# A change to a kernel

A Trainium2 kernel in Tile. Each change is traced through the code before it is run; then its result is given, and at the end why.

## The inputs

The reference program's inputs, by name, type and shape:

~~~text
L0_attn_u: float32 [4, 1024, 128]
L0_attn_A_log: float32 [128, 16]
L0_attn_W_x: float32 [96, 128]
L0_attn_W_dt: float32 [128, 64]
L0_attn_b_dt: float32 [128]
L0_attn_D_param: float32 [128]
L0_ffn_w_router: float32 [8, 128]
L0_ffn_w_up: float32 [8, 512, 128]
L0_ffn_b_up: float32 [8, 512]
L0_ffn_w_down: float32 [8, 128, 512]
L0_ffn_b_down: float32 [8, 128]
L1_attn_w_lin: float32 [496, 128]
L1_ffn_Wqkv: float32 [6, 128, 3072]
L1_ffn_q_scale: float32 [6, 64]
L1_ffn_k_scale: float32 [6, 64]
L1_ffn_Wo: float32 [6, 1024, 128]
L1_ffn_ln_g: float32 [6, 128]
L1_ffn_ln_b: float32 [6, 128]
L1_ffn_W1: float32 [6, 128, 682]
L1_ffn_b1: float32 [6, 682]
L1_ffn_W2: float32 [6, 341, 128]
L1_ffn_b2: float32 [6, 128]
~~~

## The kernel

This version passes the check below. Parts that the changes do not touch are left out, as marked.

~~~python
from contextlib import ExitStack
import numpy as np
import concourse.bass as bass
import concourse.tile as tile
from concourse import mybir
# ... lines 6 to 11 stand in the diff
PSUM = bass.MemoryType.PSUM
P = 128
NB, SEQ, D = 4, 1024, 128
NT = NB * SEQ
NTILE = NT // P
TPB = SEQ // P
BLK = 512
NBLK = NT // BLK
STATE, RANK = 16, 64
NEXP, UP = 8, 512
NUC = UP // P
# ... lines 23 to 52 stand in the diff
        return ps1.tile([P, 512], F32, tag="ps1", name=name)
    def banks(name):
        return ps2.tile([P, 2, 512], F32, tag="ps2", name=name)
    def layernorm(dst, src, n):
        st = small.tile([P, n, 6], F32, tag="st", name="st")
        mv = small.tile([P, n, 2], F32, tag="mv", name="mv")
        rs = small.tile([P, n], F32, tag="rs", name="rs")
        for g in range(n):
# ... lines 61 to 67 stand in the diff
            )
    def transpose4(name, pieces):
        ps = bank(name)
        v = ps.rearrange("p (g f) -> p g f", g=4)
        for g, piece in enumerate(pieces):
            p, m = piece.shape
            nc.tensor.transpose(v[:m, g, :p], piece, ident[:p, :p])
        return v
    def outer_norm_T(pool, dst, name):
        for blk in range(NBLK):
            xn = pool.tile([P, 4, D], F32, tag="xn", name=f"{name}_xn")
            layernorm(xn, x[:, 4 * blk : 4 * blk + 4, :], 4)
            ps = transpose4(f"{name}_T", [xn[:, g, :] for g in range(4)])
            nc.scalar.copy(dst(blk), ps.rearrange("p g f -> p (g f)"))
    def add_normed(pool, blk, yT, name):
        ps = transpose4(f"{name}_b", [yT[:, g * P : (g + 1) * P] for g in range(4)])
        yn = pool.tile([P, 4, D], F32, tag="xn", name=f"{name}_yn")
# ... lines 85 to 100 stand in the diff
    with tc.tile_pool(name="m1", bufs=1) as one, tc.tile_pool(name="m2", bufs=2) as two, tc.tile_pool(
        name="m3", bufs=3
    ) as three:
        wx = one.tile([P, RANK + 2 * STATE], F32, name="wx")
        wdt = one.tile([RANK, D], F32, name="wdt")
        bdt = one.tile([P, 1], F32, name="bdt")
        dpar = one.tile([P, 1], F32, name="dpar")
        a_neg = one.tile([P, STATE], F32, name="a_neg")
        for t, k in ((wx, "W_xT"), (wdt, "W_dtT"), (bdt, "b_dt"), (dpar, "D_param"), (a_neg, "A_log")):
            dma(out=t, in_=io[k])
        nc.scalar.activation(a_neg, a_neg, AF.Exp)
        nc.vector.tensor_scalar(a_neg, a_neg, -1.0, None, ALU.mult)
        wrep = one.tile([P, 2 * STATE, P], F32, name="wrep")
        nc.vector.tensor_copy(wrep, wx[:, RANK:, None].to_broadcast([P, 2 * STATE, P]))
        uT = one.tile([P, NT], F32, name="uT")
        dt = one.tile([P, NT], F32, name="dt")
        ex = one.tile([P, NT], F32, name="ex")
        outer_norm_T(two, lambda blk: uT[:, blk * BLK : (blk + 1) * BLK], "m")
        for blk in range(NBLK):
            sl = slice(blk * BLK, (blk + 1) * BLK)
            pr = bank("pr")
            nc.tensor.matmul(pr[:RANK, :], wx[:, :RANK], uT[:, sl], start=True, stop=True)
            dtr = two.tile([RANK, BLK], F32, name="dtr")
            nc.scalar.copy(dtr, pr[:RANK, :])
            pz = bank("pz")
            nc.tensor.matmul(pz, wdt, dtr, start=True, stop=True)
            za = two.tile([P, BLK], F32, name="za")
            nc.scalar.activation(za, pz, AF.Abs, bias=bdt)
            nc.scalar.activation(ex[:, sl], za, AF.Exp, scale=-1.0)
            nc.vector.tensor_scalar(dt[:, sl], pz, bdt, 0.0, ALU.add, ALU.max)
        for b in range(NB):
            sl = slice(b * SEQ, (b + 1) * SEQ)
            w = two.tile([P, SEQ], F32, name="w")
            lw = two.tile([P, SEQ], F32, name="lw")
            nc.vector.tensor_scalar(w, ex[:, sl], 1.0, None, ALU.add)
            nc.scalar.activation(lw, w, AF.Ln)
            nc.vector.scalar_tensor_tensor(w, w, -1.0, ex[:, sl], ALU.add, ALU.subtract)
            nc.gpsimd.tensor_tensor(out=lw, in0=lw, in1=w, op=ALU.subtract)
            nc.gpsimd.tensor_tensor(out=dt[:, sl], in0=dt[:, sl], in1=lw, op=ALU.add)
        for b in range(NB):
            sl = slice(b * SEQ, (b + 1) * SEQ)
            dtu = two.tile([P, SEQ], F32, name="dtu")
            nc.gpsimd.tensor_tensor(out=dtu, in0=dt[:, sl], in1=uT[:, sl], op=ALU.mult)
            y = two.tile([P, SEQ], F32, name="y")
            def spread(n, name):
                ps = banks(name)
                for j in range(2):
                    nc.tensor.matmul(
                        ps[:, j, :],
                        wrep[:, n, :],
                        uT[:, b * SEQ + j * BLK : b * SEQ + (j + 1) * BLK],
# ... lines 152 to 154 left out
                return ps.rearrange("p j f -> p (j f)")
            for n in range(STATE):
                ab = three.tile([P, SEQ], F32, name="ab")
                nc.scalar.activation(ab, dt[:, sl], AF.Exp, scale=a_neg[:, n : n + 1])
                h = three.tile([P, SEQ], F32, name="h")
                db = three.tile([P, SEQ], F32, name="db")
                nc.vector.tensor_tensor(out=db, in0=spread(n, "bsel"), in1=dtu, op=ALU.mult)
                nc.vector.tensor_tensor_scan(h, ab, db, 0.0, ALU.mult, ALU.add)
                hc = y if n == 0 else db
                nc.vector.tensor_tensor(out=hc, in0=spread(STATE + n, "csel"), in1=h, op=ALU.mult)
                if n:
                    nc.gpsimd.tensor_tensor(out=y, in0=y, in1=hc, op=ALU.add)
            nc.vector.scalar_tensor_tensor(y, uT[:, sl], dpar, y, ALU.mult, ALU.add)
            for j in range(2):
                add_normed(two, 2 * b + j, y[:, j * BLK : (j + 1) * BLK], "m")
def moe(tc, io, banks, bank, outer_norm_T, add_normed, transpose4, ident):
    nc = tc.nc
    dma = nc.sync.dma_start
    with tc.tile_pool(name="e1", bufs=1) as one, tc.tile_pool(name="e2", bufs=2) as two, tc.tile_pool(
        name="e3", bufs=4
    ) as four:
        wr = one.tile([P, NEXP], F32, name="wr")
        bup = one.tile([P, NEXP, NUC], F32, name="bup")
        bdn = one.tile([NEXP, D], F32, name="bdn")
        wup = one.tile([P, NEXP, UP], F32, name="wup")
        wdn = one.tile([P, NEXP, NUC, D], F32, name="wdn")
        for t, k in ((wr, "w_rT"), (bup, "b_upT"), (bdn, "b_dn")):
            dma(out=t, in_=io[k])
        for e in range(NEXP):
            dma(out=wup[:, e, :], in_=io["w_upT"][:, e, :])
            dma(out=wdn[:, e, :, :], in_=io["w_dnT"][:, e, :, :])
        xT = one.tile([P, NT], F32, name="xT")
        outer_norm_T(two, lambda blk: xT[:, blk * BLK : (blk + 1) * BLK], "e")
        pl = bank("pl")[:, : NTILE * NEXP].rearrange("p (t e) -> p t e", e=NEXP)
        for t in range(NTILE):
            nc.tensor.matmul(pl[:, t, :], xT[:, t * P : (t + 1) * P], wr, start=True, stop=True)
        lg = one.tile([P, NTILE, NEXP], F32, name="lg")
        nc.vector.tensor_copy(lg, pl)
        rank = one.tile([P, NEXP], F32, name="rank")
        for e in range(NEXP):
            nc.gpsimd.memset(rank[:, e : e + 1], float(NEXP - e))
        full = [P, NTILE, NEXP]
        gates = one.tile(full, F32, name="gates")
        top = one.tile([P, 2, NTILE], F32, name="top")
        best = one.tile([P, NTILE], F32, name="best")
        hot = [one.tile(full, F32, name=f"hot{i}") for i in range(2)]
        for i in range(2):
            nc.vector.tensor_reduce(out=top[:, i, :], in_=lg, op=ALU.max, axis=AX.X)
            nc.vector.tensor_tensor(
                out=hot[i], in0=lg, in1=top[:, i, :, None].to_broadcast(full), op=ALU.is_equal
            )
            nc.vector.tensor_tensor(
                out=hot[i], in0=hot[i], in1=rank[:, None, :].to_broadcast(full), op=ALU.mult
            )
            nc.vector.tensor_reduce(out=best, in_=hot[i], op=ALU.max, axis=AX.X)
            nc.vector.tensor_tensor(
                out=hot[i],
                in0=rank[:, None, :].to_broadcast(full),
# ... lines 213 to 215 left out
            if i == 0:
                nc.vector.tensor_scalar(gates, hot[0], -2.0 * 1.5e38, 1.5e38, ALU.mult, ALU.add)
                nc.vector.tensor_scalar(gates, gates, 2.0, None, ALU.mult)
                nc.vector.tensor_tensor(out=lg, in0=lg, in1=gates, op=ALU.min)
        ed = one.tile([P, NTILE], F32, name="ed")
        wgt = one.tile([P, 2, NTILE], F32, name="wgt")
        nc.vector.tensor_tensor(out=ed, in0=top[:, 1, :], in1=top[:, 0, :], op=ALU.subtract)
        nc.scalar.activation(ed, ed, AF.Exp)
        nc.vector.tensor_scalar(best, ed, 1.0, None, ALU.add)
        nc.vector.reciprocal(wgt[:, 0, :], best)
        nc.vector.tensor_tensor(out=wgt[:, 1, :], in0=ed, in1=wgt[:, 0, :], op=ALU.mult)
        for i in range(2):
            nc.vector.tensor_tensor(
                out=hot[i], in0=hot[i], in1=wgt[:, i, :, None].to_broadcast(full), op=ALU.mult
            )
        nc.vector.tensor_tensor(out=gates, in0=hot[0], in1=hot[1], op=ALU.add)
        gT = one.tile([NEXP, NT], F32, name="gT")
        for q in range(NBLK):
            ps = transpose4("gTp", [gates[:, 4 * q + g, :] for g in range(4)])
            nc.scalar.copy(
                gT[:, q * BLK : (q + 1) * BLK], ps[:NEXP].rearrange("p g f -> p (g f)")
            )
        sel = one.tile([NEXP, NEXP, P], F32, name="sel")
        nc.vector.tensor_copy(sel, ident[:NEXP, :NEXP, None].to_broadcast([NEXP, NEXP, P]))
        for blk in range(NBLK):
            sl = slice(blk * BLK, (blk + 1) * BLK)
            py = banks("py")[:, 0, :]
            nc.tensor.matmul(py, bdn, gT[:, sl], start=True, stop=False)
            def down(e, uc, hg):
                last = e == NEXP - 1 and uc == NUC - 1
                nc.tensor.matmul(py, wdn[:, e, uc, :], hg, start=False, stop=last)
            waiting = []
            for e in range(NEXP):
                pg = bank("pg")
                nc.tensor.matmul(pg, sel[:, e, :], gT[:, sl], start=True, stop=True)
                gb = two.tile([P, BLK], F32, name="gb")
                nc.scalar.copy(gb, pg)
                for uc in range(NUC):
                    pu = bank("pu")
                    nc.tensor.matmul(
                        pu, wup[:, e, uc * P : (uc + 1) * P], xT[:, sl], start=True, stop=True
                    )
                    hg = four.tile([P, BLK], F32, name="hg")
                    nc.scalar.activation(hg, pu, AF.Gelu, bias=bup[:, e, uc : uc + 1])
                    nc.vector.tensor_tensor(out=hg, in0=hg, in1=gb, op=ALU.mult)
                    waiting.append((e, uc, hg))
                    if len(waiting) > 2:
                        down(*waiting.pop(0))
            for w in waiting:
                down(*w)
            yT = two.tile([P, BLK], F32, name="yT")
            nc.scalar.copy(yT, py)
            add_normed(two, blk, yT, "e")
def dynconv(tc, io, banks, bank, outer_norm_T, add_normed, ident):
    nc = tc.nc
    dma = nc.sync.dma_start
    with tc.tile_pool(name="c1", bufs=1) as one, tc.tile_pool(name="c2", bufs=2) as two:
        wl = one.tile([P, CH * CK], F32, name="wl")
        dma(out=wl, in_=io["w_linT"])
        row = PADL + SEQ
        xp = one.tile([P, NB, row], F32, name="xp")
        nc.gpsimd.memset(xp[:, :, :PADL], 0.0)
        outer_norm_T(
            two,
            lambda blk: xp[:, blk // 2, PADL + (blk % 2) * BLK : PADL + (blk % 2 + 1) * BLK],
            "c",
        )
        for blk in range(NBLK):
            b = blk // 2
            yT = two.tile([P, BLK], F32, name="yT")
            for g in range(4):
                t0 = (blk % 2) * BLK + g * P
                pw = bank("pw")
                nc.tensor.matmul(
                    pw[:, : CH * CK], xp[:, b, PADL + t0 : PADL + t0 + P], wl, start=True, stop=True
                )
                pv = pw[:, : CH * CK].rearrange("p (h k) -> p h k", k=CK)
                mx = two.tile([P, CH], F32, name="mx")
                nc.vector.tensor_reduce(out=mx, in_=pv, op=ALU.max, axis=AX.X)
                ew = two.tile([P, CH, CK], F32, name="ew")
                nc.vector.tensor_tensor(
                    out=ew, in0=pv, in1=mx[:, :, None].to_broadcast([P, CH, CK]), op=ALU.subtract
                )
                nc.scalar.activation(ew, ew, AF.Exp)
                sm = two.tile([P, CH], F32, name="sm")
                nc.vector.tensor_reduce(out=sm, in_=ew, op=ALU.add, axis=AX.X)
                nc.vector.reciprocal(sm, sm)
                nc.vector.tensor_tensor(
                    out=ew, in0=ew, in1=sm[:, :, None].to_broadcast([P, CH, CK]), op=ALU.mult
                )
                wr = two.tile([P, CK, CH, CR], F32, name="wr")
                for r in range(CR):
                    eng = nc.gpsimd if r % 4 == 0 else nc.scalar
                    copy = eng.tensor_copy if r % 4 == 0 else eng.copy
                    copy(wr[:, :, :, r], ew.rearrange("p h k -> p k h"))
                pr = two.tile([P, CK, P], F32, name="pr")
                for k0 in range(0, CK, 8):
                    n = min(8, CK - k0)
                    pb = banks("pb").rearrange("p j (k f) -> p (j k) f", f=P)
                    for k in range(n):
                        nc.tensor.transpose(
                            pb[:, k, :], wr[:, k0 + k].rearrange("p h r -> p (h r)"), ident
                        )
                    nc.vector.tensor_tensor(
                        out=pr[:, k0 : k0 + n, :],
                        in0=pb[:, :n, :],
                        in1=window(xp[:, b, :], t0 + k0, n, P),
                        op=ALU.mult,
                    )
                nc.vector.tensor_reduce(
                    out=yT[:, g * P : (g + 1) * P],
                    in_=pr.rearrange("p k f -> p f k"),
                    op=ALU.add,
# ... lines 329 to 584 stand in the diff
    inv_freq = (f(1.0) / f(10000.0) ** (half / f(DH))).astype(f)
    t = np.arange(SEQ, dtype=f)
    fr = t[:, None] * inv_freq[None, :]
    base = (half + f(0.4 * DH)) / f(1.4 * DH)
    sc = base[None, :] ** ((t - f(SEQ // 2)) / f(WIN // 2))[:, None]
    cos, sin = np.cos(fr), np.sin(fr)
    rows = []
    for s in (f(8.0) * sc, f(1.0) / sc):
        rows.append(np.concatenate([cos * s, cos * s], -1))
        rows.append(np.concatenate([-sin * s, sin * s], -1))
# ... lines 595 to 605 stand in the diff
    swap = lambda a: np.concatenate([a[:, DH // 2 :], a[:, : DH // 2]], -1)
    return {
        "u": c(i["L0_attn_u"]),
        "A_log": c(i["L0_attn_A_log"]),
        "W_xT": c(i["L0_attn_W_x"].T),
        "W_dtT": c(i["L0_attn_W_dt"].T),
        "b_dt": c(i["L0_attn_b_dt"][:, None]),
        "D_param": c(i["L0_attn_D_param"][:, None]),
        "w_rT": c(i["L0_ffn_w_router"].T),
        "w_upT": c(i["L0_ffn_w_up"].transpose(2, 0, 1)),
        "b_upT": c(i["L0_ffn_b_up"].reshape(NEXP, NUC, P).transpose(2, 0, 1)),
# ... lines 617 to 623 stand in the diff
        "ln_bT": c(i["L1_ffn_ln_b"].T),
        "W1": c(i["L1_ffn_W1"]),
        "b1T": c(i["L1_ffn_b1"].T),
        "W2": c(i["L1_ffn_W2"]),
        "b2T": c(i["L1_ffn_b2"].T),
        "rot": rotary(),
        "mask": band(),
    }
def kernel(**inputs):
    import concourse.bacc as bacc
    from concourse.bass_utils import run_bass_kernel_spmd
    nc = bacc.Bacc("TRN2", target_bir_lowering=False, num_devices=1)
    given = layouts({k: np.asarray(v) for k, v in inputs.items()})
    arrays = {f"in_{k}": a for k, a in given.items()}
    io = {
        k: nc.dram_tensor(f"in_{k}", a.shape, mybir.dt.from_np(a.dtype), kind="ExternalInput").ap()
        for k, a in given.items()
    }
    out = nc.dram_tensor("out_0", (NB, SEQ, D), F32, kind="ExternalOutput").ap()
    with tile.TileContext(nc) as tc:
        sandwich(tc, io, out)
    r = run_bass_kernel_spmd(nc, [arrays], core_ids=[0])
    return r.results[0]["out_0"]
~~~

## The check

Each version is built for the chip and then run in the instruction-level simulator with its race detector on. The run must end, and the outputs must be finite and agree with the reference within bounds. A version can fail by a data race, a semaphore race, a deadlock, NaN or inf, wrong values, a read of memory that it has not written, or a refusal by the build. The simulator fills memory that was never written with NaN and refuses most reads of bytes that still belong to an earlier tile. Tile gives a tile its slot at its first write; tiles of one tag take their slots in the order in which the code first writes them, while other ready work may be reordered; a deadlock over slots is found when the kernel is built. The race detector takes semaphore waits and drains, with what follows from them, as order. Queue order serves between TensorE's matmuls and transposes, except in the row-tile case below; on another engine it does not order a compute instruction's write after an earlier compute instruction's read, whatever the distance. It also counts as data races, when nothing orders them, two engines on one PSUM bank and 32-partition quadrant, reads included; two matmuls from different row tiles of one tiling mode into one bank and quadrant; and two Pool instructions in which different Q7 cores both read or both write the same 16 partitions, the cores being counted from each operand's start partition. A wait on an engine's compute instruction covers its earlier compute instructions. Most reads of SBUF or PSUM bytes last written under another tensor's name are refused, padding included.

## Change 1, to the kernel above

~~~diff
--- before.py
+++ after.py
@@ -6,6 +6,7 @@
 from concourse.masks import make_identity
 from concourse._compat import with_exitstack
 F32 = mybir.dt.float32
+BF16 = mybir.dt.bfloat16
 AF = mybir.ActivationFunctionType
 ALU = mybir.AluOpType
 AX = mybir.AxisListType
@@ -23,30 +24,33 @@
 CH, CK, CR = 16, 31, 8
 PADL = CK - 1
 DEPTH, HEADS, DH, WIN = 6, 16, 64, 32
+PRE = 3 * WIN
 INNER = HEADS * DH
 DI = 341
-KC = 96
 EPS = 1e-5
-BIG = 3.0e38
+BIG = 1.0e30
 DI_CHUNKS = [(0, 128), (128, 128), (256, 85)]
 def window(ap, first, n_outer, n_inner):
     base = ap[:, first : first + 1]
     return bass.AP(base.tensor, base.offset, [list(base.ap[0]), [1, n_outer], [1, n_inner]])
 @with_exitstack
-def sandwich(ctx: ExitStack, tc: tile.TileContext, io: dict, out: bass.AP, stages=(1, 2, 3, 4)):
+def sandwich(ctx: ExitStack, tc: tile.TileContext, io: dict, out: bass.AP):
     nc = tc.nc
     dma = nc.sync.dma_start
     const = ctx.enter_context(tc.tile_pool(name="const", bufs=1))
     small = ctx.enter_context(tc.tile_pool(name="small", bufs=4))
-    ps1 = ctx.enter_context(tc.tile_pool(name="ps1", bufs=4, space=PSUM))
-    ps2 = ctx.enter_context(tc.tile_pool(name="ps2", bufs=2, space=PSUM))
+    front = ctx.enter_context(ExitStack())
+    ps1 = front.enter_context(tc.tile_pool(name="ps1", bufs=4, space=PSUM))
+    ps2 = front.enter_context(tc.tile_pool(name="ps2", bufs=2, space=PSUM))
     ident = const.tile([P, P], F32, name="ident")
     make_identity(nc, ident)
-    mhalf = const.tile([P, HEADS], F32, name="mhalf")
+    mhalf = const.tile([P, 2, HEADS], F32, name="mhalf")
     nc.gpsimd.memset(mhalf, -0.5)
-    x = const.tile([P, NTILE, D], F32, name="x")
+    x = front.enter_context(tc.tile_pool(name="xp", bufs=1)).tile([P, NTILE, D], F32, name="x")
     xin = io["u"].rearrange("b (t p) d -> p (b t) d", p=P)
     xout = out.rearrange("b (t p) d -> p (b t) d", p=P)
+    dram = ctx.enter_context(tc.tile_pool(name="dram", bufs=1, space=bass.MemoryType.DRAM))
+    kept = [dram.tile([P, 4, D], F32, name=f"kept{blk}") for blk in range(NBLK)]
     for b in range(NB):
         dma(out=x[:, b * TPB : (b + 1) * TPB, :], in_=xin[:, b * TPB : (b + 1) * TPB, :])
     def bank(name):
@@ -61,7 +65,7 @@
             nc.vector.bn_stats(out=st[:, g, :], in_=src[:, g, :])
             nc.vector.bn_aggr(out=mv[:, g, :], in_=st[:, g, :])
         nc.vector.tensor_scalar(rs, mv[:, :, 1], EPS, None, ALU.add)
-        nc.gpsimd.tensor_tensor(out=rs, in0=rs, in1=mhalf[:, :n], op=ALU.pow)
+        nc.gpsimd.tensor_tensor(out=rs, in0=rs, in1=mhalf[:, 0, :n], op=ALU.pow)
         for g in range(n):
             nc.vector.tensor_scalar(
                 dst[:, g, :], src[:, g, :], mv[:, g, 0:1], rs[:, g : g + 1], ALU.subtract, ALU.mult
@@ -85,16 +89,13 @@
         layernorm(yn, ps, 4)
         xs = x[:, 4 * blk : 4 * blk + 4, :]
         nc.gpsimd.tensor_tensor(out=xs, in0=xs, in1=yn, op=ALU.add)
-    if 1 in stages:
-        mamba(tc, io, banks, bank, outer_norm_T, add_normed)
-    if 2 in stages:
-        moe(tc, io, banks, bank, outer_norm_T, add_normed, transpose4, ident)
-    if 3 in stages:
-        dynconv(tc, io, banks, bank, outer_norm_T, add_normed, ident)
-    if 4 in stages:
-        transformer(tc, io, banks, bank, outer_norm_T, add_normed, transpose4, layernorm, small, mhalf)
-    for b in range(NB):
-        dma(out=xout[:, b * TPB : (b + 1) * TPB, :], in_=x[:, b * TPB : (b + 1) * TPB, :])
+    mamba(tc, io, banks, bank, outer_norm_T, add_normed)
+    moe(tc, io, banks, bank, outer_norm_T, add_normed, transpose4, ident)
+    dynconv(tc, io, banks, bank, outer_norm_T, add_normed, ident)
+    for blk in range(NBLK):
+        dma(out=kept[blk], in_=x[:, 4 * blk : 4 * blk + 4, :])
+    front.close()
+    transformer(tc, io, small, ident, mhalf, kept, xout, layernorm)
 def mamba(tc, io, banks, bank, outer_norm_T, add_normed):
     nc = tc.nc
     dma = nc.sync.dma_start
@@ -329,256 +330,336 @@
                     axis=AX.X,
                 )
             add_normed(two, blk, yT, "c")
-def transformer(tc, io, banks, bank, outer_norm_T, add_normed, transpose4, layernorm, small, mhalf):
+def transformer(tc, io, small, ident, mhalf, kept, xout, layernorm):
     nc = tc.nc
     dma = nc.sync.dma_start
-    with tc.tile_pool(name="t1", bufs=1) as one, tc.tile_pool(name="t2", bufs=2) as two:
-        hT = one.tile([P, NB, SEQ], F32, name="hT")
-        outer_norm_T(two, lambda blk: hT[:, blk // 2, (blk % 2) * BLK : (blk % 2 + 1) * BLK], "t")
-        tab = one.tile([P, 4, TPB, DH], F32, name="tab")
-        scl = one.tile([P, DEPTH, 4, DH], F32, name="scl")
-        mask = one.tile([P, 2, KC], F32, name="mask")
+    HALF = P // 2
+    with tc.tile_pool(name="t1", bufs=1) as one, tc.tile_pool(name="t2", bufs=2) as two, tc.tile_pool(
+        name="t3", bufs=3
+    ) as three, tc.tile_pool(name="q1", bufs=2, space=PSUM) as q1, tc.tile_pool(
+        name="q2", bufs=3, space=PSUM
+    ) as q2:
+        def bank(name):
+            return q1.tile([P, 512], F32, tag="q1", name=name)
+        def banks(name):
+            return q2.tile([P, 2, 512], F32, tag="q2", name=name)
+        COLS = PRE + SEQ + 2 * WIN + 2
+        hs = [one.tile([P, NB, COLS], F32, name=f"hs{k}") for k in range(2)]
+        for k in range(2):
+            nc.gpsimd.memset(hs[k][:, :, : PRE + 1], 0.0)
+            nc.gpsimd.memset(hs[k][:, :, PRE + SEQ :], 0.0)
+        def halves(k, b, c0, n):
+            return [
+                (slice(0, HALF), hs[k][:HALF, b, PRE + c0 : PRE + c0 + n]),
+                (slice(HALF, P), hs[k][HALF:, b, PRE + c0 + 1 : PRE + c0 + 1 + n]),
+            ]
+        mask = one.tile([P, 2, 64], BF16, name="mask")
+        identb = one.tile([P, P], BF16, name="identb")
+        nc.vector.tensor_copy(identb, ident)
         lng = one.tile([P, DEPTH], F32, name="lng")
         lnb = one.tile([P, DEPTH], F32, name="lnb")
         b1 = one.tile([P, 2, 3, DEPTH], F32, name="b1")
         b2 = one.tile([P, DEPTH], F32, name="b2")
-        for t, k in ((tab, "rot"), (mask, "mask"), (lng, "ln_gT"), (lnb, "ln_bT"), (b2, "b2T")):
+        maskf = one.tile([P, 2, 64], F32, name="maskf")
+        for t, k in ((maskf, "mask"), (lng, "ln_gT"), (lnb, "ln_bT"), (b2, "b2T")):
             dma(out=t, in_=io[k])
-        dma(
-            out=scl.rearrange("p l s d -> p (l s d)"),
-            in_=io["qk_scale"].rearrange("l s d -> (l s d)").partition_broadcast(P),
-        )
+        nc.vector.tensor_copy(mask, maskf)
         for g in range(2):
             for k, (c0, m) in enumerate(DI_CHUNKS):
                 dma(out=b1[:m, g, k, :], in_=io["b1T"][g * DI + c0 : g * DI + c0 + m, :])
+        def transpose4(name, pieces):
+            ps = bank(name)
+            v = ps.rearrange("p (g f) -> p g f", g=4)
+            for g, piece in enumerate(pieces):
+                nc.tensor.transpose(v[:, g, :], piece, ident)
+            return v
+        for blk in range(NBLK):
+            xn = two.tile([P, 4, D], F32, tag="xn", name="t_xn")
+            xs = two.tile([P, 4, D], F32, tag="ge", name="t_x")
+            dma(out=xs, in_=kept[blk])
+            layernorm(xn, xs, 4)
+            ps = transpose4("t_T", [xn[:, g, :] for g in range(4)])
+            flat = ps.rearrange("p g f -> p (g f)")
+            for rows, dst in halves(0, blk // 2, (blk % 2) * BLK, BLK):
+                nc.scalar.copy(dst, flat[rows])
         def weights(l):
-            wqkv = two.tile([P, 3 * INNER], F32, tag="wqkv", name=f"wqkv{l}")
-            wo = two.tile([P, INNER // P, D], F32, tag="wo", name=f"wo{l}")
+            wqk = two.tile([P, 2 * INNER], F32, tag="wqk", name=f"wqk{l}")
+            wvwo = two.tile([P, 2, INNER // P, D], F32, tag="zT", name=f"wvwo{l}")
+            wv, wo = wvwo[:, 0], wvwo[:, 1]
+            wvo = two.tile([P, 2, INNER // P, D], F32, tag="wvo", name=f"wvo{l}")
             w1 = two.tile([P, 2 * DI], F32, tag="w1", name=f"w1_{l}")
             w2 = two.tile([P, 3, D], F32, tag="w2", name=f"w2_{l}")
-            for s in range(3):
+            for s in range(2):
                 dma(
-                    out=wqkv[:, s * INNER : (s + 1) * INNER],
+                    out=wqk[:, s * INNER : (s + 1) * INNER],
                     in_=io["Wqkv"][l, :, s * INNER : (s + 1) * INNER],
                 )
+            dma(out=wv, in_=io["WvT"][l])
             dma(out=wo, in_=io["Wo"][l].rearrange("(k p) d -> p k d", p=P))
             dma(out=w1, in_=io["W1"][l])
             dma(out=w2[:, :2, :], in_=io["W2"][l, : 2 * P].rearrange("(k p) d -> p k d", p=P))
             dma(out=w2[: DI - 2 * P, 2, :], in_=io["W2"][l, 2 * P :])
+            for j in range(2):
+                ps = banks("vo")
+                for a in range(4):
+                    for e in range(2):
+                        rows = slice(e * 64, (e + 1) * 64)
+                        nc.tensor.matmul(
+                            ps[:, e, a * P : (a + 1) * P],
+                            wv[rows, 4 * j + a, :],
+                            wo[rows, 4 * j + a, :],
+                            start=True,
+                            stop=True,
+                        )
+                nc.scalar.copy(
+                    wvo[:, :, 4 * j : 4 * j + 4, :].rearrange("p e a d -> p e (a d)"), ps
+                )
             rot = two.tile([P, 4, TPB, DH], F32, tag="rot", name=f"rot{l}")
+            scl = two.tile([P, 4, DH], F32, tag="scl", name=f"scl{l}")
+            dma(out=rot, in_=io["rot"])
+            dma(
+                out=scl.rearrange("p s d -> p (s d)"),
+                in_=io["qk_scale"][l].rearrange("s d -> (s d)").partition_broadcast(P),
+            )
             for s in range(4):
                 nc.gpsimd.tensor_tensor(
                     out=rot[:, s],
-                    in0=tab[:, s],
-                    in1=scl[:, l, s, None, :].to_broadcast([P, TPB, DH]),
+                    in0=rot[:, s],
+                    in1=scl[:, s, None, :].to_broadcast([P, TPB, DH]),
                     op=ALU.mult,
                 )
-            return wqkv, wo, w1, w2, rot
-        def shifted(b):
-            xs = two.tile([P, WIN + SEQ], F32, tag="xs", name="xs")
-            half = P // 2
-            nc.gpsimd.memset(xs[:, : WIN + 1], 0.0)
-            nc.scalar.copy(xs[:half, WIN:], hT[:half, b, :])
-            nc.gpsimd.tensor_copy(xs[half:, WIN + 1 :], hT[half:, b, : SEQ - 1])
-            return xs
-        def project(xs, t, w):
-            wqkv, rot = w[0], w[4]
-            lhs = xs[:, WIN + t * P : WIN + (t + 1) * P]
+            return wqk, wvo, w1, w2, rot
+        full = [P, HEADS, DH]
+        half = [P, HEADS, DH // 2]
+        def project(b, t, w):
+            wqk, rot = w[0], w[4]
+            lhs = hs[0][:, b, PRE + t * P : PRE + (t + 1) * P]
             rs = []
+            ss = small.tile([P, 2, HEADS], F32, tag="ss", name="ss")
             for s in range(2):
                 ps = banks("qk")
                 for j in range(2):
                     nc.tensor.matmul(
                         ps[:, j, :],
                         lhs,
-                        wqkv[:, s * INNER + j * 512 : s * INNER + (j + 1) * 512],
+                        wqk[:, s * INNER + j * 512 : s * INNER + (j + 1) * 512],
                         start=True,
                         stop=True,
                     )
                 pv = ps.rearrange("p j (h d) -> p (j h) d", d=DH)
-                sq = two.tile([P, HEADS, DH], F32, tag="sq", name="sq")
+                sq = three.tile(full, F32, tag="sq", name="sq")
                 nc.scalar.activation(sq, pv, AF.Square)
-                ss = small.tile([P, HEADS], F32, tag="ss", name="ss")
-                nc.vector.tensor_reduce(out=ss, in_=sq, op=ALU.add, axis=AX.X)
-                nc.vector.tensor_scalar(ss, ss, 1e-24, None, ALU.max)
-                nc.gpsimd.tensor_tensor(out=ss, in0=ss, in1=mhalf, op=ALU.pow)
-                r = two.tile([P, HEADS, DH], F32, tag="r", name="r")
-                full = [P, HEADS, DH]
-                half = [P, HEADS, DH // 2]
+                nc.vector.tensor_reduce(out=ss[:, s, :], in_=sq, op=ALU.add, axis=AX.X)
+                r = two.tile(full, F32, tag=f"r{s}", name="r")
+                rb = three.tile(full, F32, tag="sq", name="rb")
                 cos, sin = rot[:, 2 * s, t, None, :], rot[:, 2 * s + 1, t, None, :]
                 nc.vector.tensor_tensor(out=r, in0=pv, in1=cos.to_broadcast(full), op=ALU.mult)
                 for lo, hi in ((0, DH // 2), (DH // 2, 0)):
                     nc.vector.tensor_tensor(
-                        out=sq[:, :, lo : lo + DH // 2],
+                        out=rb[:, :, lo : lo + DH // 2],
                         in0=pv[:, :, hi : hi + DH // 2],
                         in1=sin[:, :, lo : lo + DH // 2].to_broadcast(half),
                         op=ALU.mult,
                     )
-                nc.vector.tensor_tensor(out=r, in0=r, in1=sq, op=ALU.add)
+                nc.gpsimd.tensor_tensor(out=r, in0=r, in1=rb, op=ALU.add)
+                rs.append(r)
+            nc.vector.tensor_scalar(ss, ss, 1e-24, None, ALU.max)
+            nc.gpsimd.tensor_tensor(out=ss, in0=ss, in1=mhalf, op=ALU.pow)
+            for s in range(2):
                 nc.gpsimd.tensor_tensor(
-                    out=r, in0=r, in1=ss[:, :, None].to_broadcast(full), op=ALU.mult
-                )
-                rs.append(r)
-            v = two.tile([KC, 2, INNER], F32, tag="v", name="v")
-            for c in range(2):
-                for j in range(2):
-                    pv = bank("pv")
-                    nc.tensor.matmul(
-                        pv[:KC, :],
-                        xs[:, t * P + c * 64 : t * P + c * 64 + KC],
-                        wqkv[:, 2 * INNER + j * 512 : 2 * INNER + (j + 1) * 512],
-                        start=True,
-                        stop=True,
-                    )
-                    nc.scalar.copy(v[:, c, j * 512 : (j + 1) * 512], pv[:KC, :])
-            return rs, v
+                    out=rs[s], in0=rs[s], in1=ss[:, s, :, None].to_broadcast(full), op=ALU.mult
+                )
+            return rs
         def turn(rs, prev_k):
             qT = two.tile([P, 8, P], F32, tag="qT", name="qT")
             kT = two.tile([P, 8, WIN + P], F32, tag="kT", name="kT")
             for r, dst in zip(rs, (qT, kT[:, :, WIN:])):
                 rp = r.rearrange("p (a e) d -> p a (e d)", e=2)
-                for j in range(2):
-                    pt = transpose4("qkT", [rp[:, 4 * j + g, :] for g in range(4)])
-                    nc.scalar.copy(dst[:, 4 * j : 4 * j + 4, :], pt)
+                pt = banks("qkT").rearrange("p j (a f) -> p (j a) f", f=P)
+                for a in range(8):
+                    nc.tensor.transpose(pt[:, a, :], rp[:, a, :], ident)
+                nc.scalar.copy(dst, pt)
             if prev_k is None:
                 nc.gpsimd.memset(kT[:, :, :WIN], 0.0)
             else:
                 nc.gpsimd.tensor_copy(kT[:, :, :WIN], prev_k[:, :, P:])
             return qT, kT
         def scores(t, qT, kT):
-            ats = []
-            for g in range(2):
-                ps = banks("sim")
-                sv = ps[:, :, : 4 * KC].rearrange("p e (a k) -> p e a k", k=KC)
-                for a in range(4):
+            ps = banks("sim")
+            sv = ps.rearrange("p e (a k) -> p e a k", k=2 * WIN)
+            m = mask[:, 0 if t == 0 else 1, None, :].to_broadcast([P, 8, 2 * WIN])
+            for e in range(2):
+                nc.tensor.matmul(sv[:, e], identb, m, start=True, stop=False, skip_group_check=True)
+            for a in range(8):
+                for c in range(4):
                     for e in range(2):
-                        for c in range(2):
-                            nc.tensor.matmul(
-                                sv[c * 64 : (c + 1) * 64, e, a, :],
-                                qT[e * 64 : (e + 1) * 64, 4 * g + a, c * 64 : (c + 1) * 64],
-                                kT[e * 64 : (e + 1) * 64, 4 * g + a, c * 64 : c * 64 + KC],
-                                start=True,
-                                stop=True,
-                            )
-                full = [P, 8, KC]
-                at = two.tile(full, F32, tag="at", name="at", bufs=3)
-                m = mask[:, 0 if t == 0 else 1, None, :]
-                for e in range(2):
-                    nc.vector.tensor_tensor(
-                        out=at[:, 4 * e : 4 * e + 4, :],
-                        in0=sv[:, e],
-                        in1=m.to_broadcast([P, 4, KC]),
-                        op=ALU.min,
-                    )
-                mx = small.tile([P, 8], F32, tag="mx", name="mx")
-                nc.vector.tensor_reduce(out=mx, in_=at, op=ALU.max, axis=AX.X)
-                nc.vector.tensor_tensor(
-                    out=at, in0=at, in1=mx[:, :, None].to_broadcast(full), op=ALU.subtract
-                )
-                nc.scalar.activation(at, at, AF.Exp)
-                sm = small.tile([P, 8], F32, tag="sm", name="sm")
-                nc.vector.tensor_reduce(out=sm, in_=at, op=ALU.add, axis=AX.X)
-                nc.vector.reciprocal(sm, sm)
-                nc.gpsimd.tensor_tensor(
-                    out=at, in0=at, in1=sm[:, :, None].to_broadcast(full), op=ALU.mult
-                )
-                ats.append(at)
-            return ats
-        def mix(b, t, w, ats, v):
-            wo = w[1]
-            oT = two.tile([P, 8, P], F32, tag="oT", name="oT")
-            for g in range(2):
-                aT = two.tile([KC, 8, P], F32, tag="aT", name="aT")
-                for e in range(2):
-                    pt = transpose4("aTp", [ats[g][:, 4 * e + a, :] for a in range(4)])
-                    nc.scalar.copy(aT[:, 4 * e : 4 * e + 4, :], pt[:KC])
-                po = bank("po").rearrange("p (a i) -> p a i", i=P)
-                for a in range(4):
+                        rows = slice(e * 64, (e + 1) * 64)
+                        cols = slice(c * WIN, (c + 1) * WIN)
+                        nc.tensor.matmul(
+                            sv[cols, e, a, :],
+                            qT[rows, a, cols],
+                            kT[rows, a, c * WIN : (c + 2) * WIN],
+                            start=False,
+                            stop=True,
+                            skip_group_check=True,
+                        )
+            mx = small.tile([P, 2, 8], F32, tag="mx", name="mx")
+            nc.vector.tensor_reduce(
+                out=mx.rearrange("p e a -> p (e a)"),
+                in_=ps.rearrange("p e (a k) -> p (e a) k", k=2 * WIN),
+                op=ALU.max,
+                axis=AX.X,
+            )
+            at = three.tile([P, 8, 2, 2 * WIN], F32, tag="at", name="at")
+            nc.vector.tensor_tensor(
+                out=at.rearrange("p a e k -> p e a k"),
+                in0=sv,
+                in1=mx[:, :, :, None].to_broadcast([P, 2, 8, 2 * WIN]),
+                op=ALU.subtract,
+            )
+            av = at.rearrange("p a e k -> p (a e) k")
+            nc.scalar.activation(av, av, AF.Exp)
+            sm = small.tile([P, HEADS], F32, tag="sm", name="sm")
+            nc.vector.tensor_reduce(out=sm, in_=av, op=ALU.add, axis=AX.X)
+            nc.vector.reciprocal(sm, sm)
+            nc.gpsimd.tensor_tensor(
+                out=av, in0=av, in1=sm[:, :, None].to_broadcast([P, HEADS, 2 * WIN]), op=ALU.mult
+            )
+            return at
+        def windows(b, t, chunks):
+            px = bank("px").rearrange("p (c f) -> p c f", f=P)
+            for i, c in enumerate(chunks):
+                c0 = PRE + t * P + (c - 1) * WIN
+                nc.tensor.transpose(px[:, i, :], hs[0][:, b, c0 : c0 + P], ident)
+            xw = three.tile([P, 4, P], F32, tag="xw", name="xw")
+            n = len(chunks)
+            nc.scalar.copy(xw[:, 4 - n :, :], px[:, :n, :])
+            return xw
+        def mix(b, t, w, at, before):
+            wvo = w[1]
+            xw = windows(b, t, range(4))
+            if before is None:
+                before = windows(b, t, (-2, -1))
+            pt = banks("aTp").rearrange("p j (a f) -> p (j a) f", f=P)
+            for a in range(8):
+                nc.tensor.transpose(pt[:, a, :], at[:, a].rearrange("p e k -> p (e k)"), ident)
+            aT = two.tile([P, 8, P], F32, tag="aT", name="aT")
+            nc.scalar.copy(aT, pt)
+            zT = two.tile([P, 2, 4, 8, WIN], F32, tag="zT", name="zT")
+            for j in range(2):
+                pz = banks("z").rearrange("p e (c a q) -> p e c a q", c=2, a=8)
+                for i in range(2):
+                    c = 2 * j + i
                     for e in range(2):
-                        head = 8 * g + 2 * a + e
-                        for c in range(2):
-                            nc.tensor.matmul(
-                                po[e * 64 : (e + 1) * 64, a, c * 64 : (c + 1) * 64],
-                                v[:, c, head * DH : (head + 1) * DH],
-                                aT[:, 4 * e + a, c * 64 : (c + 1) * 64],
-                                start=True,
-                                stop=True,
-                            )
-                nc.scalar.copy(oT[:, 4 * g : 4 * g + 4, :], po)
+                        rows = slice(e * 64, (e + 1) * 64)
+                        nc.tensor.matmul(
+                            pz[:, e, i],
+                            (xw if e == 0 else xw if c > 1 else before)[rows, (c + 2 * e) % 4, :],
+                            aT[rows, :, c * WIN : (c + 1) * WIN],
+                            start=True,
+                            stop=True,
+                        )
+                nc.scalar.copy(
+                    zT[:, :, 2 * j : 2 * j + 2].rearrange("p e c a q -> p e (c a q)"),
+                    pz.rearrange("p e c a q -> p e (c a q)"),
+                )
             py = bank("py")
             for a in range(8):
-                nc.tensor.matmul(py[:, :P], wo[:, a, :], oT[:, a, :], start=a == 0, stop=a == 7)
-            dst = hT[:, b, t * P : (t + 1) * P]
-            nc.vector.tensor_tensor(out=dst, in0=py[:, :P], in1=dst, op=ALU.add)
-        def attention(b, w, between):
-            xs = shifted(b)
-            rs, v = project(xs, 0, w)
-            qT, kT = turn(rs, None)
-            for t in range(TPB):
-                ats = scores(t, qT, kT)
-                this_v = v
-                if t + 1 < TPB:
-                    rs, v = project(xs, t + 1, w)
-                mix(b, t, w, ats, this_v)
-                next(between, None)
-                if t + 1 < TPB:
-                    qT, kT = turn(rs, kT)
-        def feedforward(b, l, w):
+                for e in range(2):
+                    nc.tensor.matmul(
+                        py[:, :P],
+                        wvo[:, e, a, :],
+                        zT[:, e, :, a, :],
+                        start=a + e == 0,
+                        stop=a + e == 8,
+                    )
+            for (rows, src), (_, dst) in zip(halves(0, b, t * P, P), halves(1, b, t * P, P)):
+                nc.vector.tensor_tensor(out=dst, in0=py[rows, :P], in1=src, op=ALU.add)
+            return xw
+        def feedforward(b, j, l, w):
             w1, w2 = w[2], w[3]
-            xs = shifted(b)
-            xns = []
-            for j in range(2):
-                c0 = WIN + j * BLK
-                ps = transpose4("fT", [xs[:, c0 + g * P : c0 + (g + 1) * P] for g in range(4)])
-                xn = two.tile([P, 4, D], F32, tag="xn", name="fxn")
-                layernorm(xn, ps, 4)
-                xns.append(xn)
-                yield
-            for j in range(2):
-                pt = transpose4("fB", [xns[j][:, g, :] for g in range(4)])
-                xT = two.tile([P, BLK], F32, tag="xT", name="fxT")
-                nc.scalar.activation(
-                    xT,
-                    pt.rearrange("p g f -> p (g f)"),
-                    AF.Identity,
-                    bias=lnb[:, l : l + 1],
-                    scale=lng[:, l : l + 1],
-                )
-                prods = []
-                for k, (u0, m) in enumerate(DI_CHUNKS):
-                    pg = bank("pg")
-                    nc.tensor.matmul(pg[:m], w1[:, DI + u0 : DI + u0 + m], xT, start=True, stop=True)
-                    ge = two.tile([P, BLK], F32, tag="ge", name="ge")
-                    nc.scalar.activation(ge[:m], pg[:m], AF.Gelu, bias=b1[:m, 1, k, l : l + 1])
-                    pa = bank("pa")
-                    nc.tensor.matmul(pa[:m], w1[:, u0 : u0 + m], xT, start=True, stop=True)
-                    pd = two.tile([P, BLK], F32, tag="pd", name="pd", bufs=3)
-                    nc.vector.scalar_tensor_tensor(
-                        pd[:m], pa[:m], b1[:m, 0, k, l : l + 1], ge[:m], ALU.add, ALU.mult
-                    )
-                    prods.append(pd)
-                yield
-                py = bank("fy")
-                for k, (u0, m) in enumerate(DI_CHUNKS):
-                    nc.tensor.matmul(py, w2[:m, k, :], prods[k][:m], start=k == 0, stop=k == 2)
-                dst = hT[:, b, j * BLK : (j + 1) * BLK]
-                nc.vector.scalar_tensor_tensor(dst, py, b2[:, l : l + 1], dst, ALU.add, ALU.add)
-        w = weights(0)
-        between = iter(())
-        for l in range(DEPTH):
-            ahead = None
-            for b in range(NB):
-                attention(b, w, between)
-                for _ in between:
-                    pass
-                if b == 0 and l + 1 < DEPTH:
-                    ahead = weights(l + 1)
-                between = feedforward(b, l, w)
-            w = ahead
-        for _ in between:
-            pass
+            c0 = PRE + j * BLK
+            ps = transpose4("fT", [hs[1][:, b, c0 + g * P : c0 + (g + 1) * P] for g in range(4)])
+            xn = two.tile([P, 4, D], F32, tag="xn", name="fxn")
+            layernorm(xn, ps, 4)
+            yield
+            pt = transpose4("fB", [xn[:, g, :] for g in range(4)])
+            xT = two.tile([P, BLK], F32, tag="xT", name="fxT")
+            nc.scalar.activation(
+                xT,
+                pt.rearrange("p g f -> p (g f)"),
+                AF.Identity,
+                bias=lnb[:, l : l + 1],
+                scale=lng[:, l : l + 1],
+            )
+            prods = []
+            for k, (u0, m) in enumerate(DI_CHUNKS):
+                pg = bank("pg")
+                nc.tensor.matmul(pg[:m], w1[:, DI + u0 : DI + u0 + m], xT, start=True, stop=True)
+                ge = two.tile([P, BLK], F32, tag="ge", name="ge")
+                nc.scalar.activation(ge[:m], pg[:m], AF.Gelu, bias=b1[:m, 1, k, l : l + 1])
+                pa = bank("pa")
+                nc.tensor.matmul(pa[:m], w1[:, u0 : u0 + m], xT, start=True, stop=True)
+                pd = two.tile([P, BLK], F32, tag="pd", name="pd", bufs=3)
+                nc.vector.scalar_tensor_tensor(
+                    pd[:m], pa[:m], b1[:m, 0, k, l : l + 1], ge[:m], ALU.add, ALU.mult
+                )
+                prods.append(pd)
+            yield
+            py = bank("fy")
+            for k, (u0, m) in enumerate(DI_CHUNKS):
+                nc.tensor.matmul(py, w2[:m, k, :], prods[k][:m], start=k == 0, stop=k == 2)
+            for (rows, src), (_, dst) in zip(halves(1, b, j * BLK, BLK), halves(0, b, j * BLK, BLK)):
+                nc.vector.scalar_tensor_tensor(
+                    dst, py[rows], b2[rows, l : l + 1], src, ALU.add, ALU.add
+                )
+        tiles = [(l, b, t) for l in range(DEPTH) for b in range(NB) for t in range(TPB)]
+        ws = {0: weights(0)}
+        pending = []
+        projected, attended = {}, {}
+        prev_k = None
+        seen = [None]
+        def ahead(i):
+            if i < len(tiles):
+                l, b, t = tiles[i]
+                projected[i] = project(b, t, ws[l])
+        def finish(i):
+            l, b, t = tiles[i]
+            seen[0] = mix(b, t, ws[l], attended.pop(i), seen[0] if t else None)
+            if t % 4 == 3:
+                pending.append(feedforward(b, t // 4, l, ws[l]))
+        ahead(0)
+        ahead(1)
+        for i, (l, b, t) in enumerate(tiles):
+            if (b, t) == (1, 0) and l + 1 < DEPTH:
+                ws[l + 1] = weights(l + 1)
+            qT, kT = turn(projected.pop(i), prev_k if t else None)
+            prev_k = kT
+            attended[i] = scores(t, qT, kT)
+            if i:
+                finish(i - 1)
+            ahead(i + 2)
+            if pending:
+                try:
+                    next(pending[0])
+                except StopIteration:
+                    pending.pop(0)
+        finish(len(tiles) - 1)
+        for f in pending:
+            for _ in f:
+                pass
         for blk in range(NBLK):
-            add_normed(two, blk, hT[:, blk // 2, (blk % 2) * BLK : (blk % 2 + 1) * BLK], "t")
+            ps = bank("t_b")
+            v = ps.rearrange("p (g f) -> p g f", g=4)
+            for g in range(4):
+                for rows, src in halves(0, blk // 2, (blk % 2) * BLK + g * P, P):
+                    nc.tensor.transpose(v[:, g, rows], src, ident[rows, rows])
+            yn = two.tile([P, 4, D], F32, tag="xn", name="t_yn")
+            layernorm(yn, v, 4)
+            xs = two.tile([P, 4, D], F32, tag="ge", name="t_x")
+            dma(out=xs, in_=kept[blk])
+            nc.gpsimd.tensor_tensor(out=yn, in0=yn, in1=xs, op=ALU.add)
+            dma(out=xout[:, 4 * blk : 4 * blk + 4, :], in_=yn)
 def rotary():
     f = np.float32
     half = np.arange(0, DH, 2, dtype=f)
@@ -595,11 +676,11 @@
     t4 = np.stack(rows).astype(f)
     return np.ascontiguousarray(t4.reshape(4, TPB, P, DH).transpose(2, 0, 1, 3))
 def band():
-    i = (np.arange(P) % 64)[:, None]
-    j = np.arange(KC)[None, :]
+    i = (np.arange(P) % WIN)[:, None]
+    j = np.arange(2 * WIN)[None, :]
     ok = (j >= i) & (j <= i + WIN)
-    first = ok & ((np.arange(P)[:, None] >= 64) | (j >= WIN))
-    return np.where(np.stack([first, ok], 1), np.float32(BIG), np.float32(-BIG)).astype(np.float32)
+    first = ok & ((np.arange(P)[:, None] >= WIN) | (j >= WIN))
+    return np.where(np.stack([first, ok], 1), np.float32(0.0), np.float32(-BIG)).astype(np.float32)
 def layouts(i):
     c = np.ascontiguousarray
     qs, ks = i["L1_ffn_q_scale"], i["L1_ffn_k_scale"]
@@ -617,7 +698,10 @@
         "w_dnT": c(i["L0_ffn_w_down"].reshape(NEXP, D, NUC, P).transpose(3, 0, 2, 1)),
         "b_dn": c(i["L0_ffn_b_down"]),
         "w_linT": c(i["L1_attn_w_lin"].T),
-        "Wqkv": c(i["L1_ffn_Wqkv"]),
+        "Wqkv": c(i["L1_ffn_Wqkv"][:, :, : 2 * INNER]),
+        "WvT": c(
+            i["L1_ffn_Wqkv"][:, :, 2 * INNER :].reshape(DEPTH, D, INNER // P, P).transpose(0, 3, 2, 1)
+        ),
         "qk_scale": c(np.stack([qs, swap(qs), ks, swap(ks)], 1)),
         "Wo": c(i["L1_ffn_Wo"]),
         "ln_gT": c(i["L1_ffn_ln_g"].T),
~~~

### Trace

1. Hunks in order.
- Imports and constants: `BF16`, `PRE = 96`, `BIG = 1e30`; `KC` removed.
- `sandwich`: `ps1`, `ps2` and `x` move into `front`; `mhalf` becomes [P,2,16]; DRAM tiles `kept`.
- `layernorm` reads `mhalf[:, 0, :n]`.
- `x` is copied to `kept`, `front.close()`, then `transformer`.
- `transformer`: PSUM pools `q1` (2×1 bank) and `q2` (3×2 banks); `hs[0..1]` of 1186 columns; bf16 mask added by matmul; `wvo` product; new `scores`, `windows`, `mix`, `feedforward`, driver loop and output transposes.
- `band`, `layouts`: mask [P,2,64] of 0 and -BIG; `WvT`.

2. PSUM: 2 + 6 = 8 banks, allocated after `front.close()`. It fits exactly.

3. SBUF per partition, in bytes.
- `one`: hs 2×4×1186×4 = 37952; mask 256, identb 256, maskf 512, lng/lnb/b2 96, b1 160; about 39232.
- `two`, per slot: xn 2048, ge 2048, wqk 8192, zT 8192, wvo 8192, w1 2752, w2 1536, rot 8192, scl 1024, r0 4096, r1 4096, qT 4096, kT 5120, aT 4096, xT 2048 = 65728; doubled 131456; pd 3×2048 = 6144; 137600.
- `three`: sq 12288, at 12288, xw 6144 = 30720.
- `small` ×4: st 96, mv 32, rs 32, ss 128, mx 64, sm 64 = 416, so 1664. `const` 640.
- Total 209856. The Trainium skill, page "SBUF — State Buffer", gives about 208 KiB usable, 212992. Margin about 3 KiB, so it fits by this sum.

4. Are all `hs` bytes written before reading? Memsets cover columns 0..96 and 1120..1185. Upper rows are written at 96..1119, lower rows at 97..1120. Column 96 of the lower rows stays zero: the token shift. Column 1120 of the lower rows is never read by `lhs` (at most 1119), only by `windows` and `halves`. Largest `windows` read: t=7, c=3, c0 = 96+896+64 = 1056, to 1183 < 1186. Smallest: t=0, c=-2, c0 = 0. In bounds.

5. Window indexing. Query chunk c attends keys from t·128+(c-1)·32, 64 wide. For e=0, rows 0..63 of window c are those tokens. For e=1, rows 64..127 need a window starting 64 earlier, window c-2: index (c+2)%4 is 0,1 of `xw` for c=2,3, and 2,3 of `before` for c=0,1. Window 2 of tile t-1 starts at (t-1)·128+32 = t·128-96, equal to window -2. `xw[:, 4-n:]` fills slots 2,3 for n=2, and only those are read. `xw` slots: at most before, current and the extra; 3 bufs suffice.

6. Stale or overwritten `hs[0]`? `finish` of (l,b,3) runs at the iteration for t=4 and queues `feedforward(b,0)`; steps run at t=4, 5, 6, so the write of tokens 0..511 is issued at the end of iteration t=6. By then `mix(t=4)` (iteration 5) has read window 0 from token 480, and `mix(5)` starts at token 608. `project` for tile 4 reads column 96+512, whose lower rows hold token 511, issued at iteration 2. All earlier. `mix(3)` windows read ahead into old values, which is intended. `feedforward(b,1)` reads `hs[1]` column 96+512 lower rows, written by `mix(3)`. It is queued at (b+1,0) and writes at (b+1,2); for b=3, next-layer reads of batch 3 come much later. The next layer's batch 0 projection follows its feedforward by many tiles.

7. Slot cycles. `r0`/`r1` have 2 bufs: `ahead(0)`, `ahead(1)` fill them, `turn(0)` frees before `ahead(2)`. `at` holds i-1 and i. `weights(l+1)` at (1,0) needs the slot of l-1, last used by the feedforward finishing at (l,0,2). `wvwo` shares tag `zT` and is released after the `vo` matmuls. `feedforward` holds no PSUM tile across a `yield`. `pd` has 3 bufs for 3 products. No cycle forms.

8. Row tiles in `weights`, `scores`, `mix`. In each, `rows` depends on e and the output is `ps[:, e]`, `sv[cols, e]`, `pz[:, e, i]`: row tile e always writes bank e. The two row tiles never share a bank. The mask matmul is full-array and a different tiling mode, ordered by queue.

9. Written-bits in `scores`. The mask matmul with `start=True` writes all 512 columns on 128 partitions of each bank; the scores add with `start=False`. 0 or -1e30 plus a score stays finite; every row has a valid key (j=i+32), so the max is finite and Exp gives 0 for masked entries. Values agree with the min form. `stop=a+e==8` fires only at (7,1), `start` only at (0,0).

10. Algebra. `wvo[:, e, a]` = Wv_head · Wo_head as [d, d'], head 2a+e, matching the qT layout of pair a, half e. `zT` is [d, tokens], and `py` sums Wvo^T z over 16 heads. Correct. The rotary norm is applied after the add as before.

11. Output transposes: `nc.tensor.transpose(v[:, g, rows], src, ident[rows, rows])`. `ps = bank("t_b")` is one bank. For g=0: first `src = hs[0][:64, ...]`, starting at partition 0, output columns 0..63 on 128 partitions; second `src = hs[0][64:, ...]` with `ident[64:, 64:]`, starting at partition 64, output columns 64..127 on the same 128 partitions. The Trainium skill, page "TensorE: Matmul & The Clock Gate", states that a transpose is a matmul and that the row tile follows the operands' start partition. So these are row tiles 0 and 64 of the same 64-row mode. Both write the same bank and all four quadrants. Is there a wait between them? The columns are disjoint, so there is no data dependency, and Tile gives two TensorE instructions only queue order, which does not serve across row tiles. The second transpose may wait on the Vector write of the lower rows, but that is a wait on Vector, not on the first transpose's completion. Within g=1..3 no further wait arises. The Trainium skill, page "PSUM — Partial Sum Buffer", says different row tiles must not access one bank at once. This is the race the check counts, on every block.

12. Remaining: `kept` is written by DMA and read by DMA under the same tile name, tracked by Tile. Vector ops on `py[rows]` take one PSUM input and one SBUF tensor input. The bf16 matmul writes fp32 PSUM.

13. Weighing. Space fits narrowly, no slot cycle appears, values trace correctly. The one fault found is step 11: alternating row tiles into bank `t_b` with no semaphore between them, present on every schedule. A build refusal from the tight SBUF sum is the lesser possibility. The forecast is a data race at the final transposes.

Verdict before the run: it fails with a data race (chance of passing: 17 in 100).

### Result

The version failed with a data race.

~~~text
PsumBankConflict: PSUM bank conflict (core 0): PE WRITE(t_b_43928) and the earlier PE WRITE(t_b_43928) both use PSUM bank 0, partitions 0-31, and nothing orders them: the earlier instruction is PE instruction #26937 and engine PE is only synchronized with PE instructions through #26933. PSUM collision: two Tensor Engine matmuls from different row tiles (stationary operands at SBUF partitions 0 and 64, tiling mode 64x128) write the same PSUM bank quadrant (partitions 0-127 and 0-127) without ordering. The PE array runs different row tiles of one tiling mode concurrently; on trn2 this is NRT error 1004 (PSUM_COLLISION) at 4 or more fp32 columns per matmul and silently wrong sums at 1-2 columns.
Prior Instruction I-43929 :  PE Matmult out=[dt.float32@t_b_43928_set:[[512, 128], [1, 64]]] in=[dt.float32@ident_67_set:[[128, 64], [1, 64]], dt.float32@hs0_6271_set+96:[[4744, 64], [1, 128]]] start_tensor_calc=True stop_tensor_calc=True is_transpose=True tile_size=(64, 128) tile_position=(0, 0) 
Current Instruction I-43930 :  PE Matmult out=[dt.float32@t_b_43928_set+64:[[512, 128], [1, 64]]] in=[dt.float32@ident_67_set+8256:[[128, 64], [1, 64]], dt.float32@hs0_6271_set+303713:[[4744, 64], [1, 128]]] start_tensor_calc=True stop_tensor_calc=True is_transpose=True tile_size=(64, 128) tile_position=(64, 0) 
~~~

## Trying a fix

Step 11 found this fault. Instructions I-43929 and I-43930 are its `g = 0` transposes of block 0: offset 96 is `PRE`, and 303713 is 64·4744 + 97. Gathering both halves into one 128-partition tile first leaves full-array transposes with no row tiles.

~~~diff
--- before.py
+++ after.py
@@ -650,9 +650,8 @@
                 pass
         for blk in range(NBLK):
-            ps = bank("t_b")
-            v = ps.rearrange("p (g f) -> p g f", g=4)
-            for g in range(4):
-                for rows, src in halves(0, blk // 2, (blk % 2) * BLK + g * P, P):
-                    nc.tensor.transpose(v[:, g, rows], src, ident[rows, rows])
+            yT = two.tile([P, BLK], F32, tag="xT", name="t_yT")
+            for rows, src in halves(0, blk // 2, (blk % 2) * BLK, BLK):
+                nc.scalar.copy(yT[rows], src)
+            v = transpose4("t_b", [yT[:, g * P : (g + 1) * P] for g in range(4)])
             yn = two.tile([P, 4, D], F32, tag="xn", name="t_yn")
             layernorm(yn, v, 4)
~~~

The two copies fill all 128 partitions and 512 columns of `yT`, so each transpose is full-array and one bank serves all four. Tag `xT` already has two slots of 2048 bytes, so the SBUF sum and the PSUM count stay as they are, and the feedforward tiles are all used by then. The fault sat at instruction #26937, after the layers, which speaks for the code before it. Wrong values, never compared so far, remain the main risk. Chance of passing: 90 in 100.

The patched version passed the check.

The run confirms that the cause is gone and that the outputs agree with the reference, the risk the forecast named; the patched version was not run on a chip. The patch cures the fault: no row tiles are left in the final loop. It gives up transposing straight from `hs[0]`: each block now makes two more Scalar copies, and its transposes wait for them. The code shows no other place to mend.

## Why change 1 failed

The rule comes from the message and from the Trainium skill, page "PSUM — Partial Sum Buffer": different row tiles of one tiling mode must not write one bank and quadrant at once, and software must order them. That page records error 1004 on trn2 at 4 or more fp32 columns per matmul; these write 64, so a chip would be exposed too (not run). Before the change `hT` held both halves aligned, so `add_normed` transposed all 128 partitions at once, without row tiles.

The trace in hindsight. Step 11 decided it: its pair of row tiles is the pair the message names. The build accepting the kernel settles the space doubt of steps 3 and 13 and the slot cycles of step 7. The patched version leaves `scores`, `mix` and `feedforward` unchanged, which supports steps 4 to 10 in the simulator only. Step 8 rested partly on the check's wording for the full-array mask matmul.

To carry over. When matmuls or transposes take operands starting at different partitions (such as 0 and 64), check which PSUM bank and quadrants each writes. Disjoint columns in one bank and quadrant do not separate row tiles of one tiling mode; these need different banks, disjoint quadrants, or a wait or an explicit drain that orders them, or the operands can be gathered into one full-height tile first.
